# A change to a kernel

A Trainium2 kernel in raw Bass. Each change is traced through the code before it is run; then its result is given, and at the end why.

## The inputs

From the reference program:

~~~python
kernel_name = 'mk_flamingo_gated_d1_seqx_r8_4c9a9f'
~~~

The reference program's inputs, by name, type and shape:

~~~text
x: float32 [4, 256, 256]
ctx_2048: float32 [4, 256, 256]
g_xattn: float32 [1]
g_ffn: float32 [1]
L0_ffn_w_gate_up: float32 [1408, 256]
L0_ffn_w_down: float32 [256, 704]
~~~

## The kernel

This version passes the check below. Parts that the changes do not touch are left out, as marked.

~~~python
from contextlib import ExitStack
import concourse.bass as bass
from concourse import mybir
ALU = mybir.AluOpType
ACT = mybir.ActivationFunctionType
AX = mybir.AxisListType
# ... lines 7 to 128 stand in the diff
EARLY_UNITS = [(0,), (1,)]
LATE_UNITS = [(0, 1), (2, 3)]
def score_unit(m, late, u):
    return 3 * (m - 1) + 2 + u if late else 3 * m + u
def W_CHUNKS(w1T, w2T):
    chunks = []
    for first in (0, 4, 8):
        ts = range(first, min(first + 4, 11))
        for c in range(2):
            chunks.append(([lambda g, d, t=t, c=c: g[:, t, c * P:(c + 1) * P] for t in ts],
                           w1T[:, c, ts[0] * P:(ts[-1] + 1) * P], ts[-1] + 1))
    for first in (0, 2, 4):
        chunks.append(([lambda g, d, t=t, i=i: d[:, t, i * P:(i + 1) * P] for i in (first, first + 1) for t in range(2)],
                       w2T[:, first:first + 2, :].rearrange("p c n -> p (c n)"), 13))
    return chunks
def SCALE_CHUNKS(sw1_row, sw2_row):
    return [(range(0, 4), sw1_row[:, 0:4 * P]), (range(4, 8), sw1_row[:, 4 * P:8 * P]),
            (range(8, 11), sw1_row[:, 8 * P:11 * P]), (range(11, 13), sw2_row[:, :])]
ROUND = 1.5 * 2.0**23
QMAX = 127.0
QUANT_EPS = 1e-8
LN_EPS = 1e-5
MASKED = -1e30
def flamingo_gated_block(nc, x, ctx, g_xattn, g_ffn, w_gate_up, w_down, out):
    B, S, D = x.shape
    T = B * S // P
    QT = S // P
    HD = 16
    H = D // HD
    I = w_down.shape[1]
    OT = 2 * I // P
    DT = D // P
    IC = -(-I // P)
    SLOTS = P // HD
    SCALE = float(HD) ** -0.5
# ... lines 164 to 169 left out
    with ExitStack() as stack:
        def sb(name, shape, dt=F32):
            return stack.enter_context(nc.sbuf_tensor(name, shape, dt))
        def sem(name):
            return stack.enter_context(nc.semaphore(name))
        x_sb = sb("x_sb", [P, T, D])
        ctx_sb = sb("ctx_sb", [P, T, D])
        x1 = sb("x1", [P, T, D])
        wgu_sb = sb("wgu_sb", [P, OT, D])
        wd_sb = sb("wd_sb", [P, DT, IC * P])
        w1T = sb("w1T", [P, DT, OT * P], BF16)
        w2T = sb("w2T", [P, IC, D], BF16)
        sw1_row = sb("sw1_row", [P, OT * P])
# ... lines 183 to 195 stand in the diff
        xq = sb("xq", [P, T, D], BF16)
        xqT = sb("xqT", [P, T, DT, P], BF16)
        ident = sb("ident", [P, P])
        ident_b = sb("ident_b", [P, P], BF16)
# ... lines 200 to 202 left out
        mv1 = sb("mv1", [P, T, 2])
        bn2 = sb("bn2", [P, QT, 6])
        mv2 = sb("mv2", [P, QT, 2])
# ... lines 206 to 211 stand in the diff
        nmT = sb("nmT", [P, 3, P], BF16)
        gates = sb("gates", [P, 2])
        tg = sb("tg", [P, 2])
        rden = sb("rden", [P, QT, H])
        rdg = sb("rdg", [P, QT, H])
# ... lines 217 to 219 left out
        cmax = sb("cmax", [P, T])
        amp = sb("amp", [P, T])
        sx = sb("sx", [P, T])
        rsx = sb("rsx", [P, T])
        qx = sb("qx", [P, T])
        sx_half = sb("sx_half", [P, T])
        sxx = sb("sxx", [P, T])
        h_unit = sb("h_unit", [P, T])
        h_unit_q = sb("h_unit_q", [P, T])
# ... lines 229 to 244 left out
        def banks(first, n, used=None):
            return psum[:, first * BANK:first * BANK + (used or n * BANK)]
        ps_scores = [banks(0, 2), banks(2, 2)]
        ps_q_turn = banks(4, 2).bitcast(BF16).rearrange("p (h r) -> p h r", h=H)
        ps_k_turn = banks(6, 2).bitcast(BF16).rearrange("p (h r) -> p h r", h=H)
# ... lines 250 to 252 left out
        ps_o = banks(4, 2)
        ps_att = banks(6, 2).rearrange("p (t h d) -> p t h d", t=QT, h=H)
        ps_x_turn = banks(4, 2).bitcast(BF16).rearrange("p (t c r) -> p t c r", t=T, c=DT)
        ps_gu = [banks(0, 3, 2 * I), banks(3, 3, 2 * I)]
# ... lines 257 to 269 stand in the diff
        def tile(ap, n):
            return ap[:, bass.ds(n, 1)].squeeze(1) if not isinstance(n, int) else ap[:, n]
        def heads(ap):
            return ap.rearrange("p (h d) -> p h d", d=HD)
        @block.sync
        def _(sp):
            for half in range(2):
                ts = slice(half * T // 2, (half + 1) * T // 2)
                sp.dma_start(x_sb[:, ts, :], x_t[:, ts, :]).then_inc(s["x_in"], 16)
                if half == 0:
                    sp.wait_ge(s["x_in"], 16)
            sp.dma_start(gates[:, 0:1], g_xattn.unsqueeze(0).to_broadcast([P, 1])).then_inc(s["gates_in"], 16)
            sp.dma_start(gates[:, 1:2], g_ffn.unsqueeze(0).to_broadcast([P, 1])).then_inc(s["gates_in"], 16)
            sp.dma_start(wgu_sb[:, :, :], wgu_t).then_inc(s["wgu_in"], 16)
            sp.dma_start(wd_sb[:, :, 0:I], wd_t).then_inc(s["wd_in"], 16)
# ... lines 285 to 291 stand in the diff
                for e in range(2):
                    n = 2 * i + e
                    sp.wait_ge(s["o_made"], n + 3)
                    sp.dma_start(tile(out_t, n), o_sb[:, e, :]).then_inc(s["o_out"], 16)
                    sp.wait_ge(s["o_out"], 16 * n + 16)
                    sp.sem_inc(s["o_free"], 1)
        @block.gpsimd
        def _(pool):
            own = [0]
            def const(ins):
                ins.then_inc(s["pool_own"], 1)
                own[0] += 1
# ... lines 304 to 340 stand in the diff
            pool.tensor_tensor(rstd1[:, :], rstd1[:, :], neg_half[:, :], ALU.pow).then_inc(s["rstd1_made"], 1)
            k_split(1, 1)
            const(pool.memset(causal_all[:, :, :], 0.0))
            const(pool.affine_select(out=causal_all[:, :, :], in_=causal_all[:, :, :], compare_op=ALU.is_ge,
                                     fill=MASKED, base=0, pattern=[[0, 4], [-1, P]], channel_multiplier=1))
# ... lines 346 to 354 stand in the diff
                pool.tensor_scalar(wgu_sb[:, t, :], wgu_sb[:, t, :], winv[:, t:t + 1], ROUND, ALU.mult,
                                   ALU.add).then_inc(s["w_round"], 1)
# ... lines 357 to 386 stand in the diff
                pool.wait_ge(s["y_scaled"], START + n + 1)
                pool.wait_ge(s["o_free"], n + 1)
                pool.tensor_tensor(o_sb[:, e, :], y_sb[:, e, :], tile(x1, n), ALU.add).then_inc(s["o_made"], 1)
# ... lines 390 to 393 left out
                    times_up(n, n % 2)
        @block.scalar
        def _(act):
# ... lines 397 to 404 stand in the diff
            def q1(n, e):
# ... lines 406 to 417 stand in the diff
            def stack_k(n):
                act.wait_ge(s["k_turned"], n + 1)
                act.copy(tile(k_stack, n), ps_k_turn).then_inc(s["k_stacked"], 1)
            def split_step(n, e):
                q1(n, e)
                if not isinstance(n, int) or n > 0:
# ... lines 424 to 432 left out
            for c, (_, dst, _) in enumerate(W_CHUNKS(w1T, w2T)):
                act.wait_ge(s["w_turned"], c + 1)
                act.activation(dst, ps_w[c % 2][:, 0:dst.shape[-1]], ACT.Copy, bias=-ROUND).then_inc(s["w_taken"], 1)
            with act.Fori(0, B) as b:
                for u in range(UNITS):
# ... lines 438 to 444 stand in the diff
                    act.wait_ge(s["hv_made"], n - 1)
                act.activation(th[:, e, :], gu[:, e, 0:I], ACT.Tanh,
                               scale=sx_half[:, bass.ds(n, 1)]).then_inc(s["tanh_done"], 1)
            def round_h(n, e):
                act.wait_ge(s["qh_made"], n + 1)
                if not isinstance(n, int) or n >= 2:
                    act.wait_ge(s["h_turned"], START + n - 1)
                act.activation(hr[:, e, 0:I], hw[:, e, :], ACT.Copy, scale=qh[:, e:e + 1],
                               bias=ROUND).then_inc(s["hr_made"], 1)
# ... lines 454 to 471 left out
        def _(dve):
            for half in range(2):
                dve.wait_ge(s["x_in"], 16 * half + 16)
                with dve.Fori(half * T // 2, (half + 1) * T // 2) as t:
                    dve.bn_stats(tile(bn1, t), tile(x_sb, t)).then_inc(s["stats1"], 1)
            for t in range(T):
                dve.wait_ge(s["stats1"], t + 1)
                dve.bn_aggr(tile(mv1, t), tile(bn1, t)).then_inc(s["mean1"], 1)
            def ln(n, e):
# ... lines 481 to 497 stand in the diff
                    g = score_unit(m, late, u)
                    nh = 4 if late else 8
                    dve.wait_ge(s["score_ready"], g + 1)
                    dve.tensor_reduce(tile(neg_max, m)[:, nh * u:nh * u + nh],
                                      ps_scores[u % 2].rearrange("p (h k) -> p h k", h=nh), AX.X, ALU.max,
                                      negate=True).then_inc(s["score_free"], 1)
            def split_step(n, e, last=False):
# ... lines 505 to 519 left out
            dve.tensor_reduce(wmax[:, 0:OT], wgu_sb[:, :, :], AX.X, ALU.max,
                              apply_absolute_value=True).then_inc(s["w_max"], 1)
# ... lines 522 to 539 left out
            dve.tensor_tensor(nm_parts[:, 2], nm_rest[:, :, :], nm_parts[:, 1], ALU.subtract).then_inc(s["nm_split"], 1)
            dve.wait_ge(s["nm_turned"], 1)
            dve.tensor_copy(nmT[:, :, :], ps_nm).then_inc(s["nmT_made"], 1)
            for c, (ts, dst) in enumerate(SCALE_CHUNKS(sw1_row, sw2_row)):
                dve.wait_ge(s["sw_spread"], c + 1)
                dve.tensor_copy(dst, ps_sw[:, 0:len(ts) * P]).then_inc(s["sw_taken"], 1)
            dve.wait_ge(s["tg_made"], 1)
            with dve.Fori(0, B) as b:
                own = [0]
                def link(ins):
# ... lines 550 to 556 stand in the diff
                link(dve.reciprocal(rden[:, :, :], ps_att[:, :, :, HD]))
                link(dve.tensor_scalar(rdg[:, :, :], rden[:, :, :], tg[:, 0:1], None, ALU.mult))
                dve.tensor_tensor(att[:, :, :, :], ps_att[:, :, :, 0:HD],
                                  rdg[:, :, :].unsqueeze(3).to_broadcast([P, QT, H, HD]),
                                  ALU.mult).then_inc(s["o_taken"], 1)
                dve.wait_ge(s["o_taken"], START + b + 1)
                two = bass.ds(QT * b, QT)
                link(dve.tensor_tensor(x1[:, two, :], att[:, :, :, :].rearrange("p t h d -> p t (h d)"),
                                       x_sb[:, two, :], ALU.add))
                dve.sem_inc(s["stats_due"], 1)
                for t in range(QT):
                    dve.bn_stats(bn2[:, t], tile(x1, QT * b + t)).then_inc(s["post"], 1)
                own[0] += QT
                dve.wait_ge(s["post"], POST * b + own[0])
                dve.sem_inc(s["stats_due"], 1)
                for t in range(QT):
                    dve.bn_aggr(mv2[:, t], bn2[:, t]).then_inc(s["mean2"], 1)
                dve.wait_ge(s["mean2"], QT * b + QT)
                dve.tensor_scalar(rstd2[:, two], mv2[:, :, 1], LN_EPS, None, ALU.add).then_inc(s["eps2"], 1)
                for t in range(QT):
                    dve.tensor_scalar(tile(cen, QT * b + t), tile(x1, QT * b + t),
# ... lines 578 to 603 stand in the diff
            def scale_gu(n, e):
                dve.wait_ge(s["gu_ready"], n + 1)
                if not isinstance(n, int) or n >= 2:
                    dve.wait_ge(s["hw_made"], n - 1)
                dve.tensor_tensor(gu[:, e, :], ps_gu[e], sw1_row[:, :], ALU.mult).then_inc(s["gu_scaled"], 1)
            def silu_part(n, e):
# ... lines 610 to 624 stand in the diff
                                  ALU.mult).then_inc(s["h_scales"], 1)
                dve.wait_ge(s["h_scales"], 3 * n + 3)
                dve.tensor_scalar(qh[:, e:e + 1], rsh[:, e:e + 1], h_unit[:, bass.ds(n, 1)], None,
                                  ALU.mult).then_inc(s["qh_made"], 1)
            def scale_y(n, e):
                dve.wait_ge(s["y_ready"], START + n + 1)
# ... lines 631 to 651 stand in the diff
            def turn_k(n, e):
                pe.wait_ge(s["k3_made"], n + 1)
# ... lines 654 to 660 stand in the diff
                pe.wait_ge(s["q3_made"], START + n + 1)
# ... lines 662 to 668 stand in the diff
                for u in LATE_UNITS[half] if late else EARLY_UNITS[half]:
                    pe.wait_ge(s["score_free"], score_unit(m, late, u) + 1)
                    nh, nk = (2, 2 * P) if late else (4, P)
                    for bank in range(2):
                        to = ps_scores[u % 2][:, bank * BANK:(bank + 1) * BANK]
                        mask = causal_late[:, :, :, :].rearrange("p a b k -> p (a b k)") if late else \
                            causal_all[:, :, :].rearrange("p a k -> p (a k)")
                        pe.matmul(to, ident_b[:, :], mask, start=True, stop=False, skip_group_check=True)
                        for j in range(nh):
# ... lines 678 to 682 left out
                            last = pe.matmul(to[:, j * nk:(j + 1) * nk], tile(q_stack, m)[:, h, :], keys,
# ... lines 684 to 718 left out
            for c, (blocks, _, rounded) in enumerate(W_CHUNKS(w1T, w2T)):
                pe.wait_ge(s["w_round"], rounded)
                turn_w(c, [blk(wgu_sb, wd_sb) for blk in blocks])
                if c == 1:
                    pe.wait_ge(s["nm_split"], 4)
                    for part in range(3):
                        last = pe.transpose(ps_nm[:, part, :], nm_parts[:, part].rearrange("p t h -> p (t h)"),
# ... lines 726 to 729 left out
            def scores_t(b, u):
                n = UNITS * b + u
                pe.wait_ge(s["st_free"], n + 1)
                kind, first = ORDER[u]
                for j in range(4 if kind == "early" else 8):
                    h = first + j
                    if kind == "early":
                        last = pe.matmul(ps_scores[u % 2][:, j * S:(j + 1) * S], tile(k_stack, QT * b)[:, h, :],
                                         q_stack[:, bass.ds(QT * b, QT), h, :], start=True, stop=True)
                    else:
                        last = pe.matmul(ps_scores[u % 2][:, j * P:(j + 1) * P], tile(k_stack, QT * b + 1)[:, h, :],
                                         tile(q_stack, QT * b + 1)[:, h, :], start=True, stop=True)
                last.then_inc(s["st_ready"], 1)
            def values(b, u):
                n = UNITS * b + u
                pe.wait_ge(s["probs_ready"], n + 1)
                kind, first = ORDER[u]
                for j in range(4 if kind == "early" else 8):
                    h = first + j
# ... lines 749 to 760 stand in the diff
                pe.wait_ge(s["oT_made"], START + b + 1)
                pe.wait_ge(s["o_taken"], START + b)
                for t in range(QT):
                    for four in range(4):
# ... lines 765 to 790 stand in the diff
            last.then_inc(s["xq_turned"], 1)
            pe.wait_ge(s["xqT_made"], 1)
            def gate_up(n, e):
                pe.wait_ge(s["gu_scaled"], n - 1) if not isinstance(n, int) or n >= 2 else None
                for at in range(0, 2 * I, BANK):
                    to = min(at + BANK, 2 * I)
                    for c in range(DT):
                        last = pe.matmul(ps_gu[e][:, at:to], tile(xqT, n)[:, c, :], w1T[:, c, at:to],
                                         start=(c == 0), stop=(c == DT - 1))
                last.then_inc(s["gu_ready"], 1)
            def down(n, e):
                pe.wait_ge(s["hr_made"], START + n + 1)
                pe.wait_ge(s["y_scaled"], START + n)
                for c in range(IC):
                    last = pe.transpose(ps_h_turn[:, c * P:(c + 1) * P], hr[:, e, c * P:(c + 1) * P], ident[:, :])
                last.then_inc(s["h_turned"], 1)
                pe.wait_ge(s["hqT_made"], n + 1)
                for c in range(IC):
                    last = pe.matmul(ps_y, hqT[:, e, c * P:(c + 1) * P], w2T[:, c, :],
                                     start=(c == 0), stop=(c == IC - 1), skip_group_check=True)
                last.then_inc(s["y_ready"], 1)
            gate_up(0, 0)
# ... lines 813 to 820 stand in the diff
_OUTS = [((4, 256, 256), "float32")]
def kernel(**inputs):
# ... lines 823 to 828 left out
    for name in _INS:
        a = _np.ascontiguousarray(inputs[name])
        arrays[f"in_{name}_dram"] = a
        args.append(nc.dram_tensor(f"in_{name}_dram", a.shape, _mybir.dt.from_np(a.dtype), kind="ExternalInput").ap())
    for i, (shape, dtype) in enumerate(_OUTS):
        dt = _mybir.dt.from_np(_np.dtype(dtype))
        args.append(nc.dram_tensor(f"out_{i}_dram", shape, dt, kind="ExternalOutput").ap())
# ... lines 836 to 838 left out
~~~

## The check

Each version is built for the chip and then run in the instruction-level simulator with its race detector on. The run must end, and the outputs must be finite and agree with the reference within bounds. A version can fail by a data race, a semaphore race, a deadlock, NaN or inf, wrong values, a read of memory that it has not written, or a refusal by the build. The simulator fills memory that was never written with NaN and refuses most reads of bytes that still belong to an earlier tile. The race detector takes semaphore waits and drains, with what follows from them, as order. Queue order serves between TensorE's matmuls and transposes, except in the row-tile case below; on another engine it does not order a compute instruction's write after an earlier compute instruction's read, whatever the distance. It also counts as data races, when nothing orders them, two engines on one PSUM bank and 32-partition quadrant, reads included; two matmuls from different row tiles of one tiling mode into one bank and quadrant; and two Pool instructions in which different Q7 cores both read or both write the same 16 partitions, the cores being counted from each operand's start partition. A wait on an engine's compute instruction covers its earlier compute instructions. Most reads of SBUF or PSUM bytes last written under another tensor's name are refused, padding included.

## Change 1, to the kernel above

~~~diff
--- before.py
+++ after.py
@@ -7,122 +7,10 @@
 F32 = mybir.dt.float32
 BF16 = mybir.dt.bfloat16
 P = 128
-POST = 8
+POST = 7
 START = 1
 BANK = 512
-UNITS = 6
-ORDER = [("early", 0), ("early", 4), ("late", 0), ("early", 8), ("early", 12), ("late", 8)]
-O_SLOT = [0, 2, 1, 3]
-EARLY_UNITS = [(0,), (1,)]
-LATE_UNITS = [(0, 1), (2, 3)]
-def score_unit(m, late, u):
-    return 3 * (m - 1) + 2 + u if late else 3 * m + u
-def W_CHUNKS(w1T, w2T):
-    chunks = []
-    for first in (0, 4, 8):
-        ts = range(first, min(first + 4, 11))
-        for c in range(2):
-            chunks.append(([lambda g, d, t=t, c=c: g[:, t, c * P:(c + 1) * P] for t in ts],
-                           w1T[:, c, ts[0] * P:(ts[-1] + 1) * P], ts[-1] + 1))
-    for first in (0, 2, 4):
-        chunks.append(([lambda g, d, t=t, i=i: d[:, t, i * P:(i + 1) * P] for i in (first, first + 1) for t in range(2)],
-                       w2T[:, first:first + 2, :].rearrange("p c n -> p (c n)"), 13))
-    return chunks
-def SCALE_CHUNKS(sw1_row, sw2_row):
-    return [(range(0, 4), sw1_row[:, 0:4 * P]), (range(4, 8), sw1_row[:, 4 * P:8 * P]),
-            (range(8, 11), sw1_row[:, 8 * P:11 * P]), (range(11, 13), sw2_row[:, :])]
-POST = 8
-BANK = 512
-UNITS = 6
-ORDER = [("early", 0), ("early", 4), ("late", 0), ("early", 8), ("early", 12), ("late", 8)]
-O_SLOT = [0, 2, 1, 3]
-EARLY_UNITS = [(0,), (1,)]
-LATE_UNITS = [(0, 1), (2, 3)]
-def score_unit(m, late, u):
-    return 3 * (m - 1) + 2 + u if late else 3 * m + u
-def W_CHUNKS(w1T, w2T):
-    chunks = []
-    for first in (0, 4, 8):
-        ts = range(first, min(first + 4, 11))
-        for c in range(2):
-            chunks.append(([lambda g, d, t=t, c=c: g[:, t, c * P:(c + 1) * P] for t in ts],
-                           w1T[:, c, ts[0] * P:(ts[-1] + 1) * P], ts[-1] + 1))
-    for first in (0, 2, 4):
-        chunks.append(([lambda g, d, t=t, i=i: d[:, t, i * P:(i + 1) * P] for i in (first, first + 1) for t in range(2)],
-                       w2T[:, first:first + 2, :].rearrange("p c n -> p (c n)"), 13))
-    return chunks
-def SCALE_CHUNKS(sw1_row, sw2_row):
-    return [(range(0, 4), sw1_row[:, 0:4 * P]), (range(4, 8), sw1_row[:, 4 * P:8 * P]),
-            (range(8, 11), sw1_row[:, 8 * P:11 * P]), (range(11, 13), sw2_row[:, :])]
-POST = 8
-BANK = 512
-UNITS = 6
-ORDER = [("early", 0), ("early", 4), ("late", 0), ("early", 8), ("early", 12), ("late", 8)]
-O_SLOT = [0, 2, 1, 3]
-EARLY_UNITS = [(0,), (1,)]
-LATE_UNITS = [(0, 1), (2, 3)]
-def score_unit(m, late, u):
-    return 3 * (m - 1) + 2 + u if late else 3 * m + u
-def W_CHUNKS(w1T, w2T):
-    chunks = []
-    for first in (0, 4, 8):
-        ts = range(first, min(first + 4, 11))
-        for c in range(2):
-            chunks.append(([lambda g, d, t=t, c=c: g[:, t, c * P:(c + 1) * P] for t in ts],
-                           w1T[:, c, ts[0] * P:(ts[-1] + 1) * P], ts[-1] + 1))
-    for first in (0, 2, 4):
-        chunks.append(([lambda g, d, t=t, i=i: d[:, t, i * P:(i + 1) * P] for i in (first, first + 1) for t in range(2)],
-                       w2T[:, first:first + 2, :].rearrange("p c n -> p (c n)"), 13))
-    return chunks
-def SCALE_CHUNKS(sw1_row, sw2_row):
-    return [(range(0, 4), sw1_row[:, 0:4 * P]), (range(4, 8), sw1_row[:, 4 * P:8 * P]),
-            (range(8, 11), sw1_row[:, 8 * P:11 * P]), (range(11, 13), sw2_row[:, :])]
-POST = 8
-BANK = 512
-UNITS = 6
-ORDER = [("early", 0), ("early", 4), ("late", 0), ("early", 8), ("early", 12), ("late", 8)]
-O_SLOT = [0, 2, 1, 3]
-EARLY_UNITS = [(0,), (1,)]
-LATE_UNITS = [(0, 1), (2, 3)]
-def score_unit(m, late, u):
-    return 3 * (m - 1) + 2 + u if late else 3 * m + u
-def W_CHUNKS(w1T, w2T):
-    chunks = []
-    for first in (0, 4, 8):
-        ts = range(first, min(first + 4, 11))
-        for c in range(2):
-            chunks.append(([lambda g, d, t=t, c=c: g[:, t, c * P:(c + 1) * P] for t in ts],
-                           w1T[:, c, ts[0] * P:(ts[-1] + 1) * P], ts[-1] + 1))
-    for first in (0, 2, 4):
-        chunks.append(([lambda g, d, t=t, i=i: d[:, t, i * P:(i + 1) * P] for i in (first, first + 1) for t in range(2)],
-                       w2T[:, first:first + 2, :].rearrange("p c n -> p (c n)"), 13))
-    return chunks
-def SCALE_CHUNKS(sw1_row, sw2_row):
-    return [(range(0, 4), sw1_row[:, 0:4 * P]), (range(4, 8), sw1_row[:, 4 * P:8 * P]),
-            (range(8, 11), sw1_row[:, 8 * P:11 * P]), (range(11, 13), sw2_row[:, :])]
-BANK = 512
-UNITS = 6
-ORDER = [("early", 0), ("early", 4), ("late", 0), ("early", 8), ("early", 12), ("late", 8)]
-O_SLOT = [0, 2, 1, 3]
-EARLY_UNITS = [(0,), (1,)]
-LATE_UNITS = [(0, 1), (2, 3)]
-def score_unit(m, late, u):
-    return 3 * (m - 1) + 2 + u if late else 3 * m + u
-def W_CHUNKS(w1T, w2T):
-    chunks = []
-    for first in (0, 4, 8):
-        ts = range(first, min(first + 4, 11))
-        for c in range(2):
-            chunks.append(([lambda g, d, t=t, c=c: g[:, t, c * P:(c + 1) * P] for t in ts],
-                           w1T[:, c, ts[0] * P:(ts[-1] + 1) * P], ts[-1] + 1))
-    for first in (0, 2, 4):
-        chunks.append(([lambda g, d, t=t, i=i: d[:, t, i * P:(i + 1) * P] for i in (first, first + 1) for t in range(2)],
-                       w2T[:, first:first + 2, :].rearrange("p c n -> p (c n)"), 13))
-    return chunks
-def SCALE_CHUNKS(sw1_row, sw2_row):
-    return [(range(0, 4), sw1_row[:, 0:4 * P]), (range(4, 8), sw1_row[:, 4 * P:8 * P]),
-            (range(8, 11), sw1_row[:, 8 * P:11 * P]), (range(11, 13), sw2_row[:, :])]
-BANK = 512
+RING = 3
 UNITS = 6
 ORDER = [("early", 0), ("early", 4), ("late", 0), ("early", 8), ("early", 12), ("late", 8)]
 O_SLOT = [0, 2, 1, 3]
@@ -183,13 +71,14 @@
         sw2_row = sb("sw2_row", [P, D])
         k_stack = sb("k_stack", [P, T, H, P], BF16)
         q_stack = sb("q_stack", [P, T, H, P], BF16)
-        k_parts = sb("k_parts", [P, 2, H, SLOTS, HD], BF16)
-        q_parts = sb("q_parts", [P, 2, H, SLOTS, HD], BF16)
-        k_rest = sb("k_rest", [P, 2, H, HD])
-        q_rest = sb("q_rest", [P, 2, H, HD])
-        q_ln = sb("q_ln", [P, 2, H, HD])
-        v_aug = sb("v_aug", [P, QT, H, 32])
-        probs = sb("probs", [P, UNITS, 1024])
+        k_perm = x1
+        k_parts = sb("k_parts", [P, 2, SLOTS, D], BF16)
+        q_parts = sb("q_parts", [P, 2, SLOTS, D], BF16)
+        k_rest = sb("k_rest", [P, 2, D])
+        q_rest = sb("q_rest", [P, 2, D])
+        q_ln = sb("q_ln", [P, 2, D])
+        v_aug = sb("v_aug", [P, T, H, 32])
+        probs = sb("probs", [P, RING, 1024])
         oT = sb("oT", [P, 4, S])
         att = sb("att", [P, QT, H, HD])
         cen = sb("cen", [P, T, D])
@@ -206,6 +95,7 @@
         rstd1 = sb("rstd1", [P, T])
         rstd2 = sb("rstd2", [P, T])
         neg_half = sb("neg_half", [P, T])
+        neg_one = sb("neg_one", [P, T])
         neg_max = sb("neg_max", [P, T, H])
         nm_rest = sb("nm_rest", [P, T, H])
         nm_parts = sb("nm_parts", [P, 3, T, H], BF16)
@@ -257,13 +147,13 @@
         ps_h_turn = banks(6, 2, IC * P)
         ps_y = psum[:, 8 * BANK - D:8 * BANK]
         s = {n: sem(n) for n in """x_in ctx_in gates_in wgu_in wd_in nm_rows o_out
-            credits pool_own ident_made q_padded mask_made hr_padded tg_made
+            pool_own ident_made q_padded mask_made hr_padded tg_made
             stats1 mean1 rstd1_made q_ready q1_made qr_made q2_made q3_made q_turned q_stacked
-            k1_made kr_made k2_made k3_made k_turned k_stacked
+            k_permuted k1_made kr_made k2_made k3_made k_turned k_stacked
             score_ready score_free nm_split nm_turned nmT_made
             w_max w_scaled w_inv w_round w_turned w_taken sw_spread sw_taken
             st_ready st_free probs_ready probs_free v_ready oT_made o_turned o_taken post stats_due mean2 cmax_made
-            eps2 rstd2_made x_scales xr_made xq_made xq_turned xqT_made
+            eps2 x_scales x_scaled xr_made xq_made xq_turned xqT_made
             gu_ready gu_scaled tanh_done hv_made hw_made hmax_made h_scales qh_made hr_made h_turned hqT_made
             y_ready y_scaled o_made o_free""".split()}
         block = stack.enter_context(nc.Block())
@@ -285,7 +175,7 @@
             sp.wait_ge(s["nmT_made"], 1)
             sp.wait_ge(s["score_ready"], 3 * T)
             for part in range(3):
-                row = 6 * HD + part
+                row = 5 * HD + part
                 sp.dma_start(q_stack[row:row + 1, :, :, :].rearrange("p t h r -> p (t h) r"),
                              nmT[:, part, :]).then_inc(s["nm_rows"], 16)
             with sp.Fori(0, T // 2) as i:
@@ -304,37 +194,39 @@
                 pool.wait_ge(s["pool_own"], own[0])
             pool.sem_inc(s["score_free"], 2)
             pool.sem_inc(s["st_free"], 2)
-            pool.sem_inc(s["probs_free"], UNITS)
+            pool.sem_inc(s["probs_free"], RING)
             pool.sem_inc(s["o_made"], 2)
             pool.sem_inc(s["o_free"], 2)
             for n in ("q_turned", "q3_made", "hr_made", "h_turned", "y_ready", "y_scaled", "oT_made", "o_taken",
                       "o_turned"):
                 pool.sem_inc(s[n], START)
             const(pool.memset(neg_half[:, :], -0.5))
-            const(pool.memset(k_parts[:, :, :, 6:8, :], 0.0))
-            const(pool.memset(k_parts[:, :, :, 6, 0:3], 1.0))
-            pool.memset(q_parts[:, :, :, 6:8, :], 0.0).then_inc(s["q_padded"], 1)
+            const(pool.memset(neg_one[:, :], -1.0))
+            const(pool.memset(k_parts[:, :, 5:8:2, :], 0.0))
+            const(pool.memset(k_parts[:, :, 5, 0:3 * H], 1.0))
+            pool.memset(q_parts[:, :, 5:8:2, :], 0.0).then_inc(s["q_padded"], 1)
             const(pool.memset(ident[:, :], 0.0))
             const(pool.affine_select(out=ident[:, :], in_=ident[:, :], compare_op=ALU.not_equal, fill=1.0, base=0,
                                      pattern=[[1, P]], channel_multiplier=-1))
             pool.tensor_scalar(ident_b[:, :], ident[:, :], 1.0, None, ALU.mult).then_inc(s["ident_made"], 1)
             def k_split(n, e):
-                k = heads(tile(ctx_sb, n))
-                rest = k_rest[:, e]
-                parts = k_parts[:, e]
-                if not isinstance(n, int) or n >= 2:
+                k, rest = k_perm[:, n], k_rest[:, e]
+                if n >= 2:
                     pool.wait_ge(s["k_turned"], n - 1)
-                pool.tensor_scalar(parts[:, :, 1:6:2, :], k.unsqueeze(2).to_broadcast([P, H, 3, HD]), 1.0, None,
+                pool.tensor_scalar(k_parts[:, e, 0:7:3], k.unsqueeze(1).to_broadcast([P, 3, D]), 1.0, None,
                                    ALU.mult).then_inc(s["k1_made"], 1)
                 pool.wait_ge(s["k1_made"], n + 1)
-                pool.tensor_tensor(rest, k, parts[:, :, 1, :], ALU.subtract).then_inc(s["kr_made"], 1)
+                pool.tensor_tensor(rest, k, k_parts[:, e, 0], ALU.subtract).then_inc(s["kr_made"], 1)
                 pool.wait_ge(s["kr_made"], n + 1)
-                pool.tensor_scalar(parts[:, :, 2:5:2, :], rest.unsqueeze(2).to_broadcast([P, H, 2, HD]), 1.0, None,
+                pool.tensor_scalar(k_parts[:, e, 1:5:3], rest.unsqueeze(1).to_broadcast([P, 2, D]), 1.0, None,
                                    ALU.mult).then_inc(s["k2_made"], 1)
                 pool.wait_ge(s["k2_made"], n + 1)
-                pool.tensor_tensor(parts[:, :, 0, :], rest, parts[:, :, 2, :], ALU.subtract).then_inc(s["k3_made"], 1)
+                pool.tensor_tensor(k_parts[:, e, 2], rest, k_parts[:, e, 1], ALU.subtract).then_inc(s["k3_made"], 1)
                 pool.wait_ge(s["k3_made"], n + 1)
-            pool.wait_ge(s["ctx_in"], 16)
+            def v_copy(n):
+                pool.tensor_scalar(v_aug[:, n, :, 0:HD], heads(ctx_sb[:, n]), 1.0, None,
+                                   ALU.mult).then_inc(s["v_ready"], 1)
+            pool.wait_ge(s["k_permuted"], 1)
             k_split(0, 0)
             pool.wait_ge(s["mean1"], T)
             const(pool.tensor_scalar(rstd1[:, :], mv1[:, :, 1], LN_EPS, None, ALU.add))
@@ -346,9 +238,13 @@
             const(pool.memset(causal_late[:, :, 0, :], 0.0))
             pool.tensor_scalar(causal_late[:, :, 1, :], causal_all[:, 0:2, :], 1.0, None,
                                ALU.mult).then_inc(s["mask_made"], 1)
-            pool.wait_ge(s["ctx_in"], 32)
+            pool.wait_ge(s["k_permuted"], 2)
             for n in range(2, T):
                 k_split(n, n % 2)
+            const(pool.memset(v_aug[:, :, :, HD:32], 0.0))
+            const(pool.memset(v_aug[:, :, :, HD], 1.0))
+            for n in range(T):
+                v_copy(n)
             const(pool.memset(wd_sb[:, :, I:IC * P], ROUND))
             pool.wait_ge(s["w_inv"], 1)
             for t in range(OT):
@@ -357,30 +253,43 @@
             for t in range(DT):
                 pool.tensor_scalar(wd_sb[:, t, 0:I], wd_sb[:, t, 0:I], winv[:, OT + t:OT + t + 1], ROUND, ALU.mult,
                                    ALU.add).then_inc(s["w_round"], 1)
-            const(pool.memset(v_aug[:, :, :, HD:32], 0.0))
-            const(pool.memset(v_aug[:, :, :, HD], 1.0))
             pool.memset(hr[:, :, I:IC * P], ROUND).then_inc(s["hr_padded"], 1)
+            def quantise_x(b):
+                two = slice(QT * b, QT * b + QT)
+                def step(ins):
+                    ins.then_inc(s["x_scales"], 1)
+                    steps[0] += 1
+                    pool.wait_ge(s["x_scales"], steps[0])
+                pool.wait_ge(s["cmax_made"], b + 1)
+                step(pool.tensor_tensor(rstd2[:, two], rstd2[:, two], neg_half[:, two], ALU.pow))
+                step(pool.tensor_tensor(amp[:, two], cmax[:, two], rstd2[:, two], ALU.mult))
+                step(pool.tensor_scalar(sx[:, two], amp[:, two], 1.0 / QMAX, QUANT_EPS, ALU.mult, ALU.max))
+                step(pool.tensor_tensor(rsx[:, two], sx[:, two], neg_one[:, two], ALU.pow))
+                step(pool.tensor_tensor(qx[:, two], rstd2[:, two], rsx[:, two], ALU.mult))
+                for t in range(QT * b, QT * b + QT):
+                    pool.tensor_scalar(cen[:, t], cen[:, t], qx[:, t:t + 1], ROUND, ALU.mult,
+                                       ALU.add).then_inc(s["xr_made"], 1)
+                pool.wait_ge(s["xr_made"], QT * b + QT)
+                pool.tensor_scalar(xq[:, two], cen[:, two], ROUND, None, ALU.subtract).then_inc(s["xq_made"], 1)
+            steps = [0]
             for b in range(B):
-                pool.wait_ge(s["probs_free"], UNITS * b + UNITS)
-                for t in range(QT):
-                    pool.tensor_scalar(v_aug[:, t, :, 0:HD], heads(tile(ctx_sb, QT * b + t)), 1.0, None,
-                                       ALU.mult).then_inc(s["v_ready"], 1)
                 for u, (kind, _) in enumerate(ORDER):
                     pool.wait_ge(s["st_free"], UNITS * b + u + 3)
                     if kind == "early":
-                        ap = probs[:, u, :].rearrange("p (h q) -> p h q", h=4)[:, :, 0:P]
+                        ap = probs[:, u % RING, :].rearrange("p (h q) -> p h q", h=4)[:, :, 0:P]
                         n_blocks = 4
                     else:
-                        ap = probs[:, u, :].rearrange("p (h q) -> p h q", h=8)
+                        ap = probs[:, u % RING, :].rearrange("p (h q) -> p h q", h=8)
                         n_blocks = 8
                     pool.affine_select(out=ap, in_=ap, compare_op=ALU.is_ge, fill=0.0, base=0,
                                        pattern=[[0, n_blocks], [1, P]],
                                        channel_multiplier=-1).then_inc(s["probs_ready"], 1)
-            pool.wait_ge(s["eps2"], B)
-            pool.tensor_tensor(rstd2[:, :], rstd2[:, :], neg_half[:, :], ALU.pow).then_inc(s["rstd2_made"], 1)
+                if b > 0:
+                    quantise_x(b - 1)
+            quantise_x(B - 1)
             def times_up(n, e):
                 pool.wait_ge(s["hv_made"], n + 1)
-                if not isinstance(n, int) or n >= 2:
+                if n >= 2:
                     pool.wait_ge(s["hr_made"], START + n - 1)
                 pool.tensor_tensor(hw[:, e, :], hv[:, e, :], gu[:, e, I:2 * I], ALU.mult).then_inc(s["hw_made"], 1)
             def residual(n, e):
@@ -397,8 +306,9 @@
             for half in range(2):
                 ts = slice(half * T // 2, (half + 1) * T // 2)
                 act.dma_start(ctx_sb[:, ts, :], ctx_t[:, ts, :]).then_inc(s["ctx_in"], 16)
-                if half == 0:
-                    act.wait_ge(s["ctx_in"], 16)
+                act.wait_ge(s["ctx_in"], 16 * half + 16)
+                act.copy(k_perm[:, ts, :].rearrange("p t (d h) -> p t d h", h=H),
+                         ctx_sb[:, ts, :].rearrange("p t (h d) -> p t d h", d=HD)).then_inc(s["k_permuted"], 1)
             act.wait_ge(s["gates_in"], 32)
             act.activation(tg[:, :], gates[:, :], ACT.Tanh).then_inc(s["tg_made"], 1)
             act.wait_ge(s["q_padded"], 1)
@@ -406,12 +316,10 @@
                 act.wait_ge(s["q_ready"], n + 1)
                 if not isinstance(n, int) or n >= 2:
                     act.wait_ge(s["q_turned"], START + n - 1)
-                act.copy(q_parts[:, e, :, 0:3, :],
-                         q_ln[:, e].unsqueeze(2).to_broadcast([P, H, 3, HD])).then_inc(s["q1_made"], 1)
+                act.copy(q_parts[:, e, 0:3], q_ln[:, e].unsqueeze(1).to_broadcast([P, 3, D])).then_inc(s["q1_made"], 1)
             def q2(n, e):
                 act.wait_ge(s["qr_made"], n + 1)
-                act.copy(q_parts[:, e, :, 3:5, :],
-                         q_rest[:, e].unsqueeze(2).to_broadcast([P, H, 2, HD])).then_inc(s["q2_made"], 1)
+                act.copy(q_parts[:, e, 3:5], q_rest[:, e].unsqueeze(1).to_broadcast([P, 2, D])).then_inc(s["q2_made"], 1)
             def stack_q(n):
                 act.wait_ge(s["q_turned"], START + n + 1)
                 act.copy(tile(q_stack, n), ps_q_turn).then_inc(s["q_stacked"], 1)
@@ -438,7 +346,7 @@
                     n = UNITS * b + u
                     act.wait_ge(s["st_ready"], n + 1)
                     act.wait_ge(s["probs_free"], n + 1)
-                    act.activation(probs[:, u, :], ps_scores[u % 2], ACT.Exp, scale=SCALE).then_inc(s["st_free"], 1)
+                    act.activation(probs[:, u % RING, :], ps_scores[u % 2], ACT.Exp, scale=SCALE).then_inc(s["st_free"], 1)
             def tanh(n, e):
                 act.wait_ge(s["gu_scaled"], n + 1)
                 if not isinstance(n, int) or n >= 2:
@@ -481,17 +389,18 @@
                 if not isinstance(n, int) or n >= 2:
                     dve.wait_ge(s["q2_made"], n - 1)
                 m = tile(mv1, n)
-                dve.tensor_scalar(q_ln[:, e], heads(tile(x_sb, n)), m[:, 0:1], rstd1[:, bass.ds(n, 1)],
+                dve.tensor_scalar(q_ln[:, e].rearrange("p (d h) -> p d h", h=H),
+                                  tile(x_sb, n).rearrange("p (h d) -> p d h", d=HD), m[:, 0:1], rstd1[:, bass.ds(n, 1)],
                                   ALU.subtract, ALU.mult).then_inc(s["q_ready"], 1)
             def q_remainder(n, e):
                 dve.wait_ge(s["q1_made"], n + 1)
                 if not isinstance(n, int) or n >= 2:
                     dve.wait_ge(s["q3_made"], START + n - 1)
-                dve.tensor_tensor(q_rest[:, e], q_ln[:, e], q_parts[:, e, :, 0, :],
+                dve.tensor_tensor(q_rest[:, e], q_ln[:, e], q_parts[:, e, 0],
                                   ALU.subtract).then_inc(s["qr_made"], 1)
             def q3(n, e):
                 dve.wait_ge(s["q2_made"], n + 1)
-                dve.tensor_tensor(q_parts[:, e, :, 5, :], q_rest[:, e], q_parts[:, e, :, 3, :],
+                dve.tensor_tensor(q_parts[:, e, 6], q_rest[:, e], q_parts[:, e, 3],
                                   ALU.subtract).then_inc(s["q3_made"], 1)
             def row_max(m, late, half):
                 for u in LATE_UNITS[half] if late else EARLY_UNITS[half]:
@@ -550,7 +459,7 @@
                     ins.then_inc(s["post"], 1)
                     own[0] += 1
                     dve.wait_ge(s["post"], POST * b + own[0])
-                dve.wait_ge(s["probs_free"], UNITS * b + 2 * UNITS)
+                dve.wait_ge(s["probs_free"], UNITS * b + UNITS + RING)
                 dve.wait_ge(s["o_turned"], START + QT * b)
                 dve.tensor_copy(oT[:, :, :], ps_o).then_inc(s["oT_made"], 1)
                 dve.wait_ge(s["o_turned"], START + QT * b + QT)
@@ -578,26 +487,17 @@
                                       mv2[:, t, 0:1], None, ALU.subtract).then_inc(s["post"], 1)
                 own[0] += QT
                 dve.wait_ge(s["post"], POST * b + own[0])
-                link(dve.tensor_reduce(cmax[:, two], cen[:, two, :], AX.X, ALU.max, apply_absolute_value=True))
-                dve.wait_ge(s["eps2"], b + 1)
+                dve.tensor_reduce(cmax[:, two], cen[:, two, :], AX.X, ALU.max,
+                                  apply_absolute_value=True).then_inc(s["cmax_made"], 1)
+                dve.wait_ge(s["cmax_made"], b + 1)
                 assert own[0] == POST
-            def scales(ins, n):
-                ins.then_inc(s["x_scales"], 1)
-                dve.wait_ge(s["x_scales"], n)
-            dve.wait_ge(s["rstd2_made"], 1)
-            scales(dve.tensor_tensor(amp[:, :], cmax[:, :], rstd2[:, :], ALU.mult), 1)
-            scales(dve.tensor_scalar(sx[:, :], amp[:, :], 1.0 / QMAX, QUANT_EPS, ALU.mult, ALU.max), 2)
-            scales(dve.reciprocal(rsx[:, :], sx[:, :]), 3)
-            scales(dve.tensor_tensor(qx[:, :], rstd2[:, :], rsx[:, :], ALU.mult), 4)
-            with dve.Fori(0, T) as t:
-                dve.tensor_scalar(tile(cen, t), tile(cen, t), qx[:, bass.ds(t, 1)], ROUND, ALU.mult,
-                                  ALU.add).then_inc(s["xr_made"], 1)
-            dve.wait_ge(s["xr_made"], T)
-            dve.tensor_scalar(xq[:, :, :], cen[:, :, :], ROUND, None, ALU.subtract).then_inc(s["xq_made"], 1)
-            scales(dve.tensor_tensor(sxx[:, :], sx[:, :], sx[:, :], ALU.mult), 5)
-            scales(dve.tensor_scalar(sx_half[:, :], sx[:, :], 0.5, None, ALU.mult), 6)
-            scales(dve.tensor_scalar(h_unit[:, :], sxx[:, :], 0.5, None, ALU.mult), 7)
-            scales(dve.tensor_scalar(h_unit_q[:, :], sxx[:, :], 0.5 / QMAX, None, ALU.mult), 8)
+            dve.wait_ge(s["xq_made"], B)
+            dve.tensor_tensor(sxx[:, :], sx[:, :], sx[:, :], ALU.mult).then_inc(s["x_scaled"], 1)
+            dve.tensor_scalar(sx_half[:, :], sx[:, :], 0.5, None, ALU.mult).then_inc(s["x_scaled"], 1)
+            dve.wait_ge(s["x_scaled"], 2)
+            dve.tensor_scalar(h_unit[:, :], sxx[:, :], 0.5, None, ALU.mult).then_inc(s["x_scaled"], 1)
+            dve.tensor_scalar(h_unit_q[:, :], sxx[:, :], 0.5 / QMAX, None, ALU.mult).then_inc(s["x_scaled"], 1)
+            dve.wait_ge(s["x_scaled"], 4)
             dve.wait_ge(s["xq_turned"], 1)
             dve.tensor_copy(xqT[:, :, :, :], ps_x_turn).then_inc(s["xqT_made"], 1)
             dve.wait_ge(s["sw_taken"], len(SCALE_CHUNKS(sw1_row, sw2_row)))
@@ -610,15 +510,17 @@
                 dve.wait_ge(s["tanh_done"], n + 1)
                 dve.scalar_tensor_tensor(out=hv[:, e, :], in0=th[:, e, :], scalar=1.0, in1=gu[:, e, 0:I],
                                          op0=ALU.add, op1=ALU.mult).then_inc(s["hv_made"], 1)
-            def scale_h(n, e):
+            def max_h(n, e):
                 dve.wait_ge(s["hw_made"], n + 1)
-                if not isinstance(n, int) or n >= 2:
-                    dve.wait_ge(s["hr_made"], START + n - 1)
                 dve.tensor_reduce(hmax[:, e:e + 1], hw[:, e, :], AX.X, ALU.max,
                                   apply_absolute_value=True).then_inc(s["hmax_made"], 1)
+            def scale_h(n, e):
                 dve.wait_ge(s["hmax_made"], n + 1)
                 dve.tensor_scalar(sh[:, e:e + 1], hmax[:, e:e + 1], h_unit_q[:, bass.ds(n, 1)], QUANT_EPS, ALU.mult,
                                   ALU.max).then_inc(s["h_scales"], 1)
+            def invert_h(n, e):
+                if not isinstance(n, int) or n >= 2:
+                    dve.wait_ge(s["hr_made"], START + n - 1)
                 dve.wait_ge(s["h_scales"], 3 * n + 1)
                 dve.reciprocal(rsh[:, e:e + 1], sh[:, e:e + 1]).then_inc(s["h_scales"], 1)
                 dve.tensor_scalar(shg[:, e:e + 1], sh[:, e:e + 1], tg[:, 1:2], None,
@@ -631,21 +533,27 @@
                 dve.wait_ge(s["o_made"], n + 1)
                 dve.scalar_tensor_tensor(out=y_sb[:, e, :], in0=ps_y, scalar=shg[:, e:e + 1], in1=sw2_row[:, :],
                                          op0=ALU.mult, op1=ALU.mult).then_inc(s["y_scaled"], 1)
-            scale_gu(0, 0)
-            silu_part(0, 0)
-            scale_gu(1, 1)
-            scale_h(0, 0)
-            silu_part(1, 1)
+            def ffn_step(n, e):
+                known = isinstance(n, int)
+                if not known or n < T:
+                    scale_gu(n, e)
+                if not known or 1 <= n <= T:
+                    max_h(n - 1, 1 - e)
+                if not known or n < T:
+                    silu_part(n, e)
+                if not known or 1 <= n <= T:
+                    scale_h(n - 1, 1 - e)
+                if not known or n >= 2:
+                    scale_y(n - 2, e)
+                if not known or 1 <= n <= T:
+                    invert_h(n - 1, 1 - e)
+            ffn_step(0, 0)
+            ffn_step(1, 1)
             with dve.Fori(1, T // 2) as i:
                 for e in range(2):
-                    n = 2 * i + e
-                    scale_gu(n, e)
-                    scale_y(n - 2, e)
-                    scale_h(n - 1, 1 - e)
-                    silu_part(n, e)
-            scale_y(T - 2, 0)
-            scale_h(T - 1, 1)
-            scale_y(T - 1, 1)
+                    ffn_step(2 * i + e, e)
+            ffn_step(T, 0)
+            ffn_step(T + 1, 1)
         @block.tensor
         def _(pe):
             pe.wait_ge(s["ident_made"], 1)
@@ -654,7 +562,8 @@
                 if not isinstance(n, int) or n > 0:
                     pe.wait_ge(s["k_stacked"], n)
                 for h in range(H):
-                    last = pe.transpose(ps_k_turn[:, h, :], k_parts[:, e, h].rearrange("p s d -> p (s d)"),
+                    last = pe.transpose(ps_k_turn[:, h, :],
+                                        k_parts[:, e, :, :].rearrange("p s (d h) -> p (s d) h", h=H)[:, :, h],
                                         ident_b[:, :])
                 last.then_inc(s["k_turned"], 1)
             def turn_q(n, e):
@@ -662,7 +571,8 @@
                 if not isinstance(n, int) or n > 0:
                     pe.wait_ge(s["q_stacked"], n)
                 for h in range(H):
-                    last = pe.transpose(ps_q_turn[:, h, :], q_parts[:, e, h].rearrange("p s d -> p (s d)"),
+                    last = pe.transpose(ps_q_turn[:, h, :],
+                                        q_parts[:, e, :, :].rearrange("p s (d h) -> p (s d) h", h=H)[:, :, h],
                                         ident_b[:, :])
                 last.then_inc(s["q_turned"], 1)
             def scores(m, late, half):
@@ -749,12 +659,12 @@
                     four, col = h // 4, 32 * (h % 4)
                     at = O_SLOT[four] * S
                     if kind == "early":
-                        last = pe.matmul(ps_o[col:col + 32, at:at + S], v_aug[:, 0, h, :],
-                                         probs[:, u, j * S:(j + 1) * S], start=True, stop=False,
+                        last = pe.matmul(ps_o[col:col + 32, at:at + S], v_aug[:, QT * b, h, :],
+                                         probs[:, u % RING, j * S:(j + 1) * S], start=True, stop=False,
                                          tile_position=(0, col), skip_group_check=True)
                     else:
-                        last = pe.matmul(ps_o[col:col + 32, at + P:at + S], v_aug[:, 1, h, :],
-                                         probs[:, u, j * P:(j + 1) * P], start=False, stop=True,
+                        last = pe.matmul(ps_o[col:col + 32, at + P:at + S], v_aug[:, QT * b + 1, h, :],
+                                         probs[:, u % RING, j * P:(j + 1) * P], start=False, stop=True,
                                          tile_position=(0, col), skip_group_check=True)
                 last.then_inc(s["probs_free"], 1)
             def turn_o(b):
@@ -765,26 +675,25 @@
                         last = pe.transpose(ps_att[:, t, 4 * four:4 * four + 4, :].rearrange("p h d -> p (h d)"),
                                             oT[:, O_SLOT[four], t * P:(t + 1) * P], ident[:, :])
                     last.then_inc(s["o_turned"], 1)
-            def batch(b, more):
-                pe.wait_ge(s["v_ready"], QT * b + QT)
-                pe.wait_ge(s["oT_made"], START + b)
-                for u in range(UNITS):
-                    values(b, u)
-                    if u + 2 < UNITS:
-                        scores_t(b, u + 2)
-                    elif more:
-                        scores_t(b + 1, u + 2 - UNITS)
-                turn_o(b)
             pe.wait_ge(s["score_free"], 3 * T + 2)
             pe.wait_ge(s["nm_rows"], 48)
             scores_t(0, 0)
             scores_t(0, 1)
             pe.wait_ge(s["w_taken"], len(W_CHUNKS(w1T, w2T)))
             pe.wait_ge(s["sw_taken"], len(sw_chunks))
-            with pe.Fori(0, B - 1) as b:
-                batch(b, True)
-            batch(B - 1, False)
-            pe.wait_ge(s["xq_made"], 1)
+            pe.wait_ge(s["v_ready"], T)
+            for b in range(B):
+                for u in range(UNITS):
+                    n = UNITS * b + u + 2
+                    if n < UNITS * B:
+                        scores_t(n // UNITS, n % UNITS)
+                    if u == 0 and b > 0:
+                        pe.wait_ge(s["oT_made"], START + b)
+                    values(b, u)
+                    if u == 1 and b > 0:
+                        turn_o(b - 1)
+            turn_o(B - 1)
+            pe.wait_ge(s["xq_made"], B)
             for t in range(T):
                 for c in range(DT):
                     last = pe.transpose(ps_x_turn[:, t, c, :], xq[:, t, c * P:(c + 1) * P], ident_b[:, :])
@@ -813,8 +722,8 @@
             gate_up(1, 1)
             with pe.Fori(0, T // 2 - 1) as i:
                 for e in range(2):
+                    gate_up(2 * i + e + 2, e)
                     down(2 * i + e, e)
-                    gate_up(2 * i + e + 2, e)
             down(T - 2, 0)
             down(T - 1, 1)
 _INS = ["x", "ctx_2048", "g_xattn", "g_ffn", "L0_ffn_w_gate_up", "L0_ffn_w_down"]
~~~

### Trace

1. Hunks in order.
- Constants: duplicates dropped, `POST` 8 to 7, `RING = 3` added.
- SBUF: `k_perm = x1`; `k_parts`/`q_parts` become [P,2,SLOTS,D]; the rests and `q_ln` become flat; `v_aug` holds T tiles; `probs` holds RING slots; `neg_one` is new.
- Semaphores: `credits` and `rstd2_made` go; `k_permuted` and `x_scaled` come.
- SP: mask row 5*HD.
- Pool: new slots in `k_split`, one-time `v_copy`, ring index, `quantise_x` per batch, `times_up` guard.
- ACT: two permuting copies, new q slots, ring index.
- DVE: permuted `q_ln`, slot 6, new `probs_free` wait, `cmax_made`, short scale block, `ffn_step`.
- PE: strided transposes, `v_aug` and ring indices, unrolled batch loop with delayed `turn_o`, `gate_up` before `down`.

2. Sizes: T=8, B=4, QT=2, D=256, H=16, HD=16, SLOTS=8. `v_aug` grows 4 KiB to 16 KiB per partition, `probs` shrinks 24 KiB to 12 KiB, and `neg_one` adds 32 bytes. The net growth is 32 bytes. Lines 229-244, which declare other buffers, are left out, so a total cannot be formed.

3. Do the slots still pair? k: `0:7:3` puts k1 in 0,3,6; `1:5:3` puts k2 in 1,4; slot 2 is k3. q: 0-2 are q1, 3-4 q2, 6 q3. The products are k1q1, k2q1, k3q1, k1q2, k2q2 and k1q3, the same six as before. Slots 5 and 7 are zero, except that `k_parts[:, :, 5, 0:3 * H]` is 1. In (d h) order these 48 elements are d=0..2 for every h, hence transposed rows 80-82. SP writes `row = 5 * HD + part` = 80-82. They match.

4. Is the transpose operand legal? In `"p s (d h) -> p (s d) h"` the s step is 256 = 16·16 and the d step is 16, so the pair folds into 128 elements of step 16. Partitions still come from dim 0. The bf16 output of 128 contiguous elements per head satisfies the paired-word rule for PE transposes in the Trainium skill.

5. Who writes `k_perm` first? ACT waits `ctx_in` 16, copies tiles 0-3, issues the second DMA, waits 32 and copies tiles 4-7. Pool waits `k_permuted` 1 before tiles 0 and 1, and 2 before `range(2, T)`. The copy has three free dims (t,d,h), like earlier operands. `v_copy` reads `ctx_sb` after `k_permuted` 2, which follows both DMA waits. Later `x1` writes by DVE follow k3, the turns and the scores, through `probs_free`. The handle is the same tensor, so no foreign name is read.

6. Q chain: padding reaches PE through `q_padded`, ACT, `q1_made`, DVE and `q3_made`. DVE writes slot 6, reads slot 3 after `q2_made`, and the remainder reads slot 0 after `q1_made`. Both sides of the `q_ln` view are [P,d,h]. Consistent.

7. Ring: `probs_free` starts at 3. ACT for n=3 waits 4, met only by `values` of unit 0, which used slot 0. At n=23 it waits 24, which is 3+21, so unit 20 is done; slot 23%3 = 20%3 = 2. Since 6 is a multiple of 3, `u % RING` equals n%3. Pool edits after `st_free` n+3, and PE reads after `probs_ready` n+1. DVE for batch b waits 6b+9, meaning all six units. All agree.

8. Can PE and ACT lock? At iteration n PE issues scores n+2, waiting `st_free` n+3, so exp n must finish. Exp n needs `values` n-3, already issued. For n=0 it needs only the initial 3. No cycle.

9. Attention output: `values(b,0)` waits `oT_made` START+b. With initial 1, this is the copy of batch b-1, so banks 4-5 are free. `turn_o(b-1)` after unit 1 waits the same value and `o_taken` START+b-1; DVE has then finished banks 6-7 of b-2. DVE overwrites `oT` after `o_turned` START+2b. For b=3, `turn_o(3)` runs after the loop. Pool calls `quantise_x(b-1)` after all six selects of b, whereas DVE needs just units 0 and 1 of b on PE for `turn_o(b-1)`, so neither holds the other.

10. `POST`: three links, two `bn_stats` and two `cen` writes make 7. The reduction moves to `cmax_made`, whose wait covers earlier DVE work, including the `rstd2` write and the `mv2` read that the removed `eps2` wait protected. Does Pool see complete inputs? `cmax_made` b+1 covers `rstd2`, `cen` and `cmax`. Each `step` waits its own count; `xr_made` waits 2b+2 before `xq`. DVE and PE wait `xq_made` B. DVE then waits `x_scaled` 2 before using `sxx`. Pow with -1 replaces a reciprocal; the operands are SBUF fp32, with `neg_one` written and waited first.

11. FFN on DVE: step 0 is gu0, silu0; step 1 is gu1, max0, silu1, scale0, invert0; step 2 is gu2, max1, silu2, scale1, y0, invert1. Step 8 is max7, scale7, y6, invert7; step 9 is y7. Could reuse race? `hmax` and `sh` of n-2 are covered by the earlier `h_scales` waits 3(n-2)+1 and 3(n-2)+3. `rsh` and `qh` are covered by `hr_made` START+n-1. For `shg`, invert n overwrites what y(n-2) read; y(n-1) precedes it and waits `y_ready`, and `down(n-1)` had waited `y_scaled` START+n-1, that is y(n-2). This closes.

12. PE order: `gate_up(2)` waits `gu_scaled` 1, from step 0, then `down(0)` waits round 0. DVE's gu2 waits `gu_ready` 3 and no longer needs `down(0)` first. Last trip i=2 issues gate_up 6,7 around down 4,5; then 6 and 7. Banks 0-5 and 6-7 remain disjoint.

13. A remaining question is ACT's FFN order. `silu_part(n)` now precedes `invert_h(n-1)`, so `tanh(n)` must be queued ahead of `round_h(n-1)`. Lines 454-471 hold that order and are left out. The printed waits show no cycle: tanh n needs gu n and hv n-2, both earlier. `times_up(n, n % 2)` is called with a Python n, so `n >= 2` builds; residual needs y(n-2), reachable before hw n is demanded in step n+1.

14. Weighing: no printed fault. The riskiest new accesses are the ring reuse, closed by `act.wait_ge(s["probs_free"], n + 1)`, and the `shg` rewrite, closed by `pe.wait_ge(s["y_scaled"], START + n)`. A hang through the unseen ACT order is the main remaining risk. The forecast is that the version will pass.

Verdict before the run: it passes the check (chance of passing: 82 in 100).

### Result

The version passed the check.

## Why change 1 passed

A near version was refused by the build:

~~~text
AssertionError: matmul: the stationary operand (lhsT) lowers to [[3584, 128], [0, 2], [256, 2], [1, 16]], which must be a [K, M] pattern with exactly one free dimension (got 4 dims including the partition dim); slice or rearrange lhsT so its free dims merge (the compiler back end: "RHS AP can only have one free dimension")
  line 553, in flamingo_gated_block: @block.tensor
  line 602, in _: split_step(0, 0)
  line 595, in split_step: turn_k(n, e)
  line 562, in turn_k: pe.transpose(ps_k_turn[0:P // 2, h, :],
~~~

From that version to this one (the hunks that bear on the fault; 5 others are left out):

~~~diff
--- before.py
+++ after.py
@@ -72,6 +72,7 @@
         k_stack = sb("k_stack", [P, T, H, P], BF16)
         q_stack = sb("q_stack", [P, T, H, P], BF16)
-        k_parts = sb("k_parts", [P, 2, 7, D], BF16)
-        q_parts = sb("q_parts", [P, 2, 7, D], BF16)
+        k_perm = x1
+        k_parts = sb("k_parts", [P, 2, SLOTS, D], BF16)
+        q_parts = sb("q_parts", [P, 2, SLOTS, D], BF16)
         k_rest = sb("k_rest", [P, 2, D])
         q_rest = sb("q_rest", [P, 2, D])
@@ -211,12 +211,14 @@
             pool.tensor_scalar(ident_b[:, :], ident[:, :], 1.0, None, ALU.mult).then_inc(s["ident_made"], 1)
             def k_split(n, e):
-                k, rest = ctx_sb[:, n], k_rest[:, e]
+                k, rest = k_perm[:, n], k_rest[:, e]
                 if n >= 2:
                     pool.wait_ge(s["k_turned"], n - 1)
-                pool.tensor_scalar(k_parts[:, e, 0], k, 1.0, None, ALU.mult).then_inc(s["k1_made"], 1)
+                pool.tensor_scalar(k_parts[:, e, 0:7:3], k.unsqueeze(1).to_broadcast([P, 3, D]), 1.0, None,
+                                   ALU.mult).then_inc(s["k1_made"], 1)
                 pool.wait_ge(s["k1_made"], n + 1)
                 pool.tensor_tensor(rest, k, k_parts[:, e, 0], ALU.subtract).then_inc(s["kr_made"], 1)
                 pool.wait_ge(s["kr_made"], n + 1)
-                pool.tensor_scalar(k_parts[:, e, 1], rest, 1.0, None, ALU.mult).then_inc(s["k2_made"], 1)
+                pool.tensor_scalar(k_parts[:, e, 1:5:3], rest.unsqueeze(1).to_broadcast([P, 2, D]), 1.0, None,
+                                   ALU.mult).then_inc(s["k2_made"], 1)
                 pool.wait_ge(s["k2_made"], n + 1)
                 pool.tensor_tensor(k_parts[:, e, 2], rest, k_parts[:, e, 1], ALU.subtract).then_inc(s["k3_made"], 1)
@@ -225,5 +227,5 @@
                 pool.tensor_scalar(v_aug[:, n, :, 0:HD], heads(ctx_sb[:, n]), 1.0, None,
                                    ALU.mult).then_inc(s["v_ready"], 1)
-            pool.wait_ge(s["ctx_in"], 16)
+            pool.wait_ge(s["k_permuted"], 1)
             k_split(0, 0)
             pool.wait_ge(s["mean1"], T)
@@ -305,6 +307,7 @@
                 ts = slice(half * T // 2, (half + 1) * T // 2)
                 act.dma_start(ctx_sb[:, ts, :], ctx_t[:, ts, :]).then_inc(s["ctx_in"], 16)
-                if half == 0:
-                    act.wait_ge(s["ctx_in"], 16)
+                act.wait_ge(s["ctx_in"], 16 * half + 16)
+                act.copy(k_perm[:, ts, :].rearrange("p t (d h) -> p t d h", h=H),
+                         ctx_sb[:, ts, :].rearrange("p t (h d) -> p t d h", d=HD)).then_inc(s["k_permuted"], 1)
             act.wait_ge(s["gates_in"], 32)
             act.activation(tg[:, :], gates[:, :], ACT.Tanh).then_inc(s["tg_made"], 1)
@@ -314,8 +317,8 @@
                 if not isinstance(n, int) or n >= 2:
                     act.wait_ge(s["q_turned"], START + n - 1)
-                act.copy(q_parts[:, e, 2], q_ln[:, e]).then_inc(s["q1_made"], 1)
+                act.copy(q_parts[:, e, 0:3], q_ln[:, e].unsqueeze(1).to_broadcast([P, 3, D])).then_inc(s["q1_made"], 1)
             def q2(n, e):
                 act.wait_ge(s["qr_made"], n + 1)
-                act.copy(q_parts[:, e, 3], q_rest[:, e]).then_inc(s["q2_made"], 1)
+                act.copy(q_parts[:, e, 3:5], q_rest[:, e].unsqueeze(1).to_broadcast([P, 2, D])).then_inc(s["q2_made"], 1)
             def stack_q(n):
                 act.wait_ge(s["q_turned"], START + n + 1)
@@ -387,5 +390,6 @@
                     dve.wait_ge(s["q2_made"], n - 1)
                 m = tile(mv1, n)
-                dve.tensor_scalar(q_ln[:, e], tile(x_sb, n), m[:, 0:1], rstd1[:, bass.ds(n, 1)],
+                dve.tensor_scalar(q_ln[:, e].rearrange("p (d h) -> p d h", h=H),
+                                  tile(x_sb, n).rearrange("p (h d) -> p d h", d=HD), m[:, 0:1], rstd1[:, bass.ds(n, 1)],
                                   ALU.subtract, ALU.mult).then_inc(s["q_ready"], 1)
             def q_remainder(n, e):
@@ -559,8 +563,7 @@
                     pe.wait_ge(s["k_stacked"], n)
                 for h in range(H):
-                    d = slice(h * HD, (h + 1) * HD)
-                    pe.transpose(ps_k_turn[0:P // 2, h, :],
-                                 k_parts[:, e, 0:2, d].unsqueeze(1).to_broadcast([P, 2, 2, HD]), ident_b[:, :])
-                    last = pe.transpose(ps_k_turn[P // 2:P, h, :], k_parts[:, e, 0:7:2, d], ident_b[:, :])
+                    last = pe.transpose(ps_k_turn[:, h, :],
+                                        k_parts[:, e, :, :].rearrange("p s (d h) -> p (s d) h", h=H)[:, :, h],
+                                        ident_b[:, :])
                 last.then_inc(s["k_turned"], 1)
             def turn_q(n, e):
@@ -569,8 +572,7 @@
                     pe.wait_ge(s["q_stacked"], n)
                 for h in range(H):
-                    d = slice(h * HD, (h + 1) * HD)
-                    pe.transpose(ps_q_turn[0:P // 2, h, :],
-                                 q_parts[:, e, 2:4, d].unsqueeze(2).to_broadcast([P, 2, 2, HD]), ident_b[:, :])
-                    last = pe.transpose(ps_q_turn[P // 2:P, h, :], q_parts[:, e, 0:7:2, d], ident_b[:, :])
+                    last = pe.transpose(ps_q_turn[:, h, :],
+                                        q_parts[:, e, :, :].rearrange("p s (d h) -> p (s d) h", h=H)[:, :, h],
+                                        ident_b[:, :])
                 last.then_inc(s["q_turned"], 1)
             def scores(m, late, half):
~~~

The likeliest place to break was the stationary operand of the rewritten `pe.transpose`, one head taken across eight slots. The near version was refused there: its lhsT lowered to `[[3584, 128], [0, 2], [256, 2], [1, 16]]`. Slots were repeated by a step-0 broadcast and each head was a 16-element run inside a 256-element slot, so the free dims could not merge. The deciding rule comes from the message: the stationary operand must have exactly one free dimension.

This version stores the repeats: `k_parts[:, e, 0:7:3]`, `k_parts[:, e, 1:5:3]`, `q_parts[:, e, 0:3]` and `q_parts[:, e, 3:5]` are written into real slots, five of the eight in each tensor. It also permutes each row to (d h), through the ACT copy into `k_perm` for k and the view `"p (d h) -> p d h"` of `q_ln` for q. In `"p s (d h) -> p (s d) h"` the d step is 16 with count 16, and 16·16 = 256 is the slot step, so the pair merges into 128 elements of step 16.

The near version's `k_parts[:, e, 0:7:2, d]` has steps 512 and 1, which do not merge either; the build stopped before it, so its refusal is not run.

On a chip. No chip run of this version is shown, and a pass in the simulator leaves that open.

The trace in hindsight. Step 4 decided it: "the s step is 256 = 16·16 and the d step is 16", one free dimension of 128 elements. Steps 3 and 5 supply the matching slots and the permuted source. The `POST` count of 7, the ring arithmetic at n=23 and the `ffn_step` order agree with the code on recount. Step 2 could form no total because declarations are left out; the build settles that the space fits. Step 13 rested on left-out lines for ACT's order of `tanh` and `round_h`, and for the caller of `times_up`; the pass settles in the simulator that neither hangs nor fails to build.

To carry over. When a change re-lays out the operand of a `pe.transpose` or matmul, write the stationary operand as step and count pairs and check that all its free dims merge into one; a step-0 repeat beside another free dim of more than one element, or a run of more than one element that is shorter than its slot and taken across several slots, does not.
